# A change to a kernel

A Trainium2 kernel in raw Bass. Each change is traced through the code before it is run; then its result is given, and at the end why.

## The inputs

From the reference program:

~~~python
kernel_name = 'mk_conv_seq_d1_conv_nhwc192_7ff0d2'
~~~

The reference program's inputs, by name, type and shape:

~~~text
x: float32 [16, 64, 64, 192]
L0_conv_g1: float32 [192]
L0_conv_b1: float32 [192]
L0_conv_w_qkv: float32 [192, 576]
L0_conv_b_qkv: float32 [576]
L0_conv_rel_pos: float32 [6, 15, 15]
L0_conv_w_proj: float32 [192, 192]
L0_conv_b_proj: float32 [192]
L0_conv_g2: float32 [192]
L0_conv_b2: float32 [192]
L0_conv_w_mlp1: float32 [192, 768]
L0_conv_b_mlp1: float32 [768]
L0_conv_w_mlp2: float32 [768, 192]
L0_conv_b_mlp2: float32 [192]
~~~

## The kernel

This version passes the check below. Parts that the changes do not touch are left out, as marked.

~~~python
from contextlib import ExitStack
import numpy as np
import concourse.bass as bass
from concourse import mybir
F32 = mybir.dt.float32
F32R = mybir.dt.float32r
ALU = mybir.AluOpType
ACT = mybir.ActivationFunctionType
AX_X = mybir.AxisListType.X
P = 128
B, H, W, C = 16, 64, 64, 192
HEADS, HD, WIN = 6, 32, 8
SHIFT = WIN // 2
WT = WIN * WIN
NWIN = W // WIN
T = WIN * W
NT = T // P
G = B * H // WIN
GPI = H // WIN
CB = C - P
HID = 4 * C
NH1 = HID // P
# ... lines 23 to 29 stand in the diff
            return ctx.enter_context(nc.sbuf_tensor(name, shape, dt))
        def sem(name):
# ... lines 32 to 50 stand in the diff
        b1_col = sb("b1_col", [P, NH1])
        bias_hid = sb("bias_hid", [P, NH1])
        bproj_all = sb("bproj_all", [P, C])
        b2_all = sb("b2_all", [P, C])
        rel_sb = sb("rel_sb", [P, HEADS, 4 * WT])
        mask_sb = sb("mask_sb", [P, 2, 4 * WT])
        bias_att = sb("bias_att", [P, 2, HEADS, 4 * WT])
        mhalf = sb("mhalf", [P, NT])
        xin = sb("xin", [P, NT, C])
        xres = sb("xres", [P, NT, C])
        stats = sb("stats", [P, 2, NT, 6])
        mv = sb("mv", [P, 2, NT, 2])
        veps = sb("veps", [P, 2, NT])
        rstd = sb("rstd", [P, 2, NT])
        xn = sb("xn", [P, 2, NT, 2 * P])
        hA_hi = sb("hA_hi", [P, T], F32R)
        hA_lo = sb("hA_lo", [P, T], F32R)
        hB = sb("hB", [P, T], F32R)
        mA_hi = sb("mA_hi", [P, T], F32R)
        mA_lo = sb("mA_lo", [P, T], F32R)
        mB = sb("mB", [P, T], F32R)
        qT = sb("qT", [P, 2, T])
        kT = sb("kT", [P, 2, T])
        vt = sb("vt", [P, NT, C])
        prob = sb("prob", [P, HEADS, 4 * WT])
# ... lines 76 to 86 stand in the diff
        prep_mm = sem("prep_mm")
        prep_bias = sem("prep_bias")
        prep_att = sem("prep_att")
        prep_half = sem("prep_half")
        passed = sem("passed")
        x_in = sem("x_in")
# ... lines 93 to 95 left out
        ln_rstd = [sem("ln1_rstd"), sem("ln2_rstd")]
        ln_norm = [sem("ln1_norm"), sem("ln2_norm")]
        ln_dup = [sem("ln1_dup"), sem("ln2_dup")]
        xres_set = sem("xres_set")
        x2b_set = sem("x2b_set")
        turned = [sem("turned1"), sem("turned2")]
        hi_set = [sem("hi1_set"), sem("hi2_set")]
        lo_set = [sem("lo1_set"), sem("lo2_set")]
# ... lines 104 to 109 stand in the diff
        s_max = sem("s_max")
        s_less = sem("s_less")
        p_exp = sem("p_exp")
        p_sum = sem("p_sum")
# ... lines 114 to 130 stand in the diff
        tiles_of_half = half_rows // P
        def half_at(g, half):
            at = (g >> 3) * (2 * GPI) + ((2 * (g & 7) + 1 + half) & (2 * GPI - 1))
            return at if isinstance(g, int) else nc.s_assert_within(at, 0, 2 * GPI * B - 1)
        def after(eng, s, value):
            if isinstance(value, int) and value <= 0:
                return
            eng.wait_ge(s, value)
        def wait_alone(eng, s, value):
            eng.wait_ge(s, value)
            if not isinstance(value, int):
                eng.sem_inc(passed, 1)
        def ww_cols(ap):
            rows = ap.rearrange("p (i c) -> p i c", c=W)
            regular = rows[:, :, SHIFT:W - SHIFT].rearrange("p i (w j) -> p w i j", j=WIN)
            ends = rows.rearrange("p i (h j) -> p i h j", j=SHIFT)
            wrapped = ends[:, :, 0:2 * NWIN:2 * NWIN - 1, :]
            return regular, wrapped
        def win_cols(ap):
            wins = ap.rearrange("p (w i j) -> p w i j", w=NWIN, j=WIN)
            regular = wins[:, 0:NWIN - 1]
            wrapped = wins[:, NWIN - 1].rearrange("p i (h j) -> p i h j", j=SHIFT)
            return regular, wrapped
        block = ctx.enter_context(nc.Block())
# ... lines 155 to 160 stand in the diff
                        xin[:, half * tiles_of_half:(half + 1) * tiles_of_half, :],
                        x_halves[half_at(g, half)].rearrange("(t p) c -> p t c", p=P),
                    ).then_inc(x_in, 16)
# ... lines 164 to 170 stand in the diff
                    ).then_inc(y_out, 16)
            load(0)
            for dst, src in (
# ... lines 174 to 180 stand in the diff
            with sp.Fori(0, G - 2) as g:
                load(g + 2)
                store(g)
            store(G - 2)
            store(G - 1)
            sp.wait_ge(y_out, 32 * G)
        @block.tensor
        def _(pe):
            def mm(dst, lhs, rhs, first=True, last=True):
                return pe.matmul(dst, lhs, rhs, start=first, stop=last)
            def prep():
                pe.wait_ge(consts_in, 12 * 16)
                col = 0
# ... lines 194 to 204 stand in the diff
            def turn(g, n, bank_a, bank_b):
                pe.wait_ge(ln_dup[n], g + 1)
                for part, bank in ((0, bank_a), (1, bank_b)):
                    for t in range(NT):
# ... lines 209 to 338 stand in the diff
                    src_r, src_w = ww_cols(bank)
                    dst_r, dst_w = win_cols(dst[:])
                    act.copy(dst_r, src_r)
                    act.copy(dst_w, src_w).then_inc(hi_set[0], 1)
                for m in range(3):
                    act.wait_ge(qk_mm, 3 * g + 1 + m)
                    if m < 2:
                        act.activation((qT, kT)[m][:, 0, :], qk_bank[m], ACT.Identity,
                                       bias=bias_qkv[:, m:m + 1]).then_inc(qk_set, 1)
                    else:
                        act.activation(qT[0:CB, 1, :], qk_bank[m][0:CB, :], ACT.Identity,
                                       bias=bias_qkv[0:CB, m:m + 1])
# ... lines 351 to 385 stand in the diff
                                    (2 * P + CB, 3 * C, 1.0)):
# ... lines 387 to 392 stand in the diff
                                    (2 * P + CB, 3 * C, 1.0)):
                        dve.tensor_scalar(raw_qkv[:, n, a:b], raw_qkv[:, n, a:b], lncol[:, n:n + 1], s,
                                          ALU.mult, ALU.mult)
                    last = dve.tensor_scalar(raw_w1[:, n, :], raw_w1[:, n, :], lncol[:, 4 + n:5 + n], None,
                                             ALU.mult)
                last.then_inc(prep_w, 1)
# ... lines 399 to 407 stand in the diff
                                  ALU.mult).then_inc(prep_bias, 1)
                for kind in range(2):
                    for h in range(HEADS):
                        last = dve.tensor_tensor(bias_att[:, kind, h, :], rel_sb[:, h, :],
                                                 mask_sb[:, kind, :], ALU.add)
                last.then_inc(prep_att, 1)
            def moments(g, n, src):
                for t in range(NT):
                    last = dve.bn_stats(stats[:, n, t, :], src[:, t, :])
                last.then_inc(ln_stats[n], 1)
                wait_alone(dve, ln_stats[n], g + 1)
# ... lines 419 to 442 stand in the diff
                    dve.wait_ge(proj_mm, 2 * g + 1 + n)
                    dve.tensor_tensor(x2[:, 2 * n:2 * n + 2, :], xres[:, 2 * n:2 * n + 2, :],
                                      pj_bank[n][:, 0:2 * C].rearrange("p (t c) -> p t c", c=C),
# ... lines 446 to 452 stand in the diff
                last.then_inc(lo_set[0], 1)
                dve.wait_ge(hi_set[0], 2 * g + 2)
# ... lines 455 to 484 stand in the diff
                    dve.reciprocal(prec[:, rows], psum_[:, rows]).then_inc(p_rec, 1)
            def mlp_lo(g):
                dve.wait_ge(hi_set[1], 2 * g + 1)
# ... lines 488 to 573 stand in the diff
        j = (j + SHIFT) % WIN
    return i.ravel(), j.ravel()
def _places():
    iq = np.zeros((P, 4 * WT), np.int64)
    jq, ik, jk, wrap = iq.copy(), iq.copy(), iq.copy(), np.zeros((P, 4 * WT), bool)
    for tp in range(2):
        for tt in range(2):
            for w in range(2):
                last = 4 * tt + 2 * tp + w == NWIN - 1
                i, j = _token("wrapped" if last else "regular")
# ... lines 584 to 588 left out
def _lay_out(inputs):
# ... lines 590 to 595 left out
        return np.stack([v[:P], np.concatenate([v[P:], v[P:]])], 1)
    order = np.concatenate([np.arange(0, P), np.arange(C, C + P), np.arange(P, C), np.arange(C + P, 2 * C),
                            np.arange(2 * C, 3 * C)])
    bq = a[p + "b_qkv"][order]
    zeros = np.zeros(CB, f)
    bqkv = np.stack([bq[0:P], bq[P:2 * P], bq[2 * P:3 * P], bq[2 * C:2 * C + P],
# ... lines 602 to 608 stand in the diff
    c = np.ascontiguousarray
    return {
        "x": c(a["x"]), "wqkv": two_parts(a[p + "w_qkv"][:, order]), "bqkv": c(bqkv), "ln": c(ln),
        "rel": c(rel), "mask": c(mask), "wproj": two_parts(a[p + "w_proj"]), "bproj": c(a[p + "b_proj"]),
        "w1": two_parts(a[p + "w_mlp1"]), "b1": c(a[p + "b_mlp1"].reshape(NH1, P).T),
# ... lines 614 to 629 stand in the diff
~~~

## The check

Each version is built for the chip and then run in the instruction-level simulator with its race detector on. The run must end, and the outputs must be finite and agree with the reference within bounds. A version can fail by a data race, a semaphore race, a deadlock, NaN or inf, wrong values, a read of memory that it has not written, or a refusal by the build. The simulator fills memory that was never written with NaN and refuses most reads of bytes that still belong to an earlier tile.

## Change 1, to the kernel above

~~~diff
--- before.py
+++ after.py
@@ -23,7 +23,7 @@
 EPS = 1e-5
 QSCALE = HD ** -0.5
 MASKED = -1e30
-HEAD_AT = [0, 4, 1, 5, 2, 3]
+HEAD_SETS = (slice(0, 4), slice(4, 6))
 def swin_block(nc, x, wqkv, bqkv, ln, rel, mask, wproj, bproj, w1, b1, w2, b2, ident, out):
     with ExitStack() as ctx:
         def sb(name, shape, dt=F32):
@@ -32,19 +32,20 @@
             return ctx.enter_context(nc.semaphore(name))
         scores = ctx.enter_context(nc.psum_tensor("scores", [P, 4, 512], F32))
         ring = ctx.enter_context(nc.psum_tensor("ring", [P, 4, 512], F32))
-        (PT0, PT1, PT2, PV0, PV1, PJ0, PJ1, TA1, TB1, QK0, QK1, QK2, V0, V1,
-         TA2, TB2, H0, H1, H2, H3, H4, H5, Y0, Y1) = [ring[:, i % 4, :] for i in range(24)]
-        qk_bank, v_bank, hid_bank, y_bank = (QK0, QK1, QK2), (V0, V1), (H0, H1, H2, H3, H4, H5), (Y0, Y1)
-        pt_bank, pv_bank, pj_bank = (PT0, PT1, PT2), (PV0, PV1), (PJ0, PJ1)
+        (PV0, PV1, TA1, TB1, PJ0, PJ1, QK0, QK1, QK2, V0, V1, V2, V3, Y0, Y1, Y2, TA2, TB2, Y3,
+         H0, H1, H2, H3, PT0, PT1, PT2, H4, H5) = [ring[:, i % 4, :] for i in range(28)]
+        qk_bank, v_bank, y_bank = (QK0, QK1, QK2), (V0, V1, V2, V3), (Y0, Y1, Y2, Y3)
+        hid_bank, pt_bank, pj_bank = (H0, H1, H2, H3, H4, H5), (PT0, PT1, PT2), (PJ0, PJ1)
         eye = sb("eye", [P, P])
         raw_qkv = sb("raw_qkv", [P, 2, 3 * C])
         raw_w1 = sb("raw_w1", [P, 2, HID])
         lncol = sb("lncol", [P, 8])
-        qkv_hi = sb("qkv_hi", [P, 2, 3 * C], F32R)
-        qkv_lo = sb("qkv_lo", [P, 2, 3 * C], F32R)
+        qkv_w = sb("qkv_w", [P, 2, 2, 3 * C], F32R)
+        qkv_hi, qkv_lo = qkv_w[:, :, 0, :], qkv_w[:, :, 1, :]
         w1_hi = sb("w1_hi", [P, 2, HID], F32R)
         w1_lo = sb("w1_lo", [P, 2, HID], F32R)
-        w2s = sb("w2s", [P, NH1, C])
+        raw_w2 = sb("raw_w2", [P, NH1, C])
+        w2_w = sb("w2_w", [P, NH1, 2, C], F32R)
         wp = sb("wp", [P, 2, C])
         bqkv_col = sb("bqkv_col", [P, 5])
         bias_qkv = sb("bias_qkv", [P, 5])
@@ -76,11 +77,13 @@
         pmax = sb("pmax", [P, HEADS * 4])
         psum_ = sb("psum_", [P, HEADS * 4])
         prec = sb("prec", [P, HEADS * 4])
-        pT = sb("pT", [P, HEADS, 2, P])
+        pT = sb("pT", [P, HEADS, NT, P])
         attT = sb("attT", [P, 2, T])
         x2 = sb("x2", [P, NT, C])
         x2b = sb("x2b", [P, NT, C])
         hid = sb("hid", [P, NH1, T])
+        hid_hi = sb("hid_hi", [P, NH1, T], F32R)
+        hid_lo = sb("hid_lo", [P, NH1, T], F32R)
         yt = sb("yt", [P, NT, C])
         consts_in = sem("consts_in")
         prep_w = sem("prep_w")
@@ -104,6 +107,7 @@
         qk_mm = sem("qk_mm")
         qk_set = sem("qk_set")
         v_mm = sem("v_mm")
+        v_part = sem("v_part")
         v_set = sem("v_set")
         s_mm = sem("s_mm")
         s_biased = sem("s_biased")
@@ -114,17 +118,19 @@
         p_rec = sem("p_rec")
         p_norm = sem("p_norm")
         pt_mm = sem("pt_mm")
-        pt_set = sem("pt_set")
+        pt_set = [sem("pt_set0"), sem("pt_set1")]
+        pt_zero = sem("pt_zero")
         pv_mm = sem("pv_mm")
-        att_set = sem("att_set")
+        att_set = [sem("attA_set"), sem("attB_set")]
         proj_mm = sem("proj_mm")
         x2_set = sem("x2_set")
         hid_mm = sem("hid_mm")
         hid_set = sem("hid_set")
+        hid_split = [sem("hid_hi_set"), sem("hid_lo_set")]
         y_mm = sem("y_mm")
+        y_part = sem("y_part")
         y_set = sem("y_set")
         y_out = sem("y_out")
-        N_CONST = 14
         half_rows = SHIFT * W
         x_halves = x.rearrange("b (r i) w c -> (b r) (i w) c", i=SHIFT)
         out_halves = out.rearrange("b (r i) w c -> (b r) (i w) c", i=SHIFT)
@@ -155,6 +161,7 @@
         @block.sync
         def _(sp):
             def load(g):
+                after(sp, ln_norm[0], g)
                 after(sp, xres_set, g)
                 for half in range(2):
                     sp.dma_start(
@@ -164,7 +171,7 @@
             def store(g):
                 for half in range(2):
                     at = half_at(g, half)
-                    wait_alone(sp, y_set, 2 * g + 1 + half)
+                    wait_alone(sp, y_set, NT * g + 2 * (half + 1))
                     sp.dma_start(
                         out_halves[at].rearrange("(t p) c -> p t c", p=P),
                         yt[:, half * tiles_of_half:(half + 1) * tiles_of_half, :],
@@ -174,7 +181,7 @@
                 (lncol[:], ln), (raw_qkv[:], wqkv), (bqkv_col[:], bqkv), (eye[:], ident),
                 (rel_sb[:], rel), (mask_sb[:], mask), (wp[:], wproj),
                 (bproj_all[:], bproj.partition_broadcast(P)), (raw_w1[:], w1), (b1_col[:], b1),
-                (w2s[:], w2), (b2_all[:], b2.partition_broadcast(P)),
+                (raw_w2[:], w2), (b2_all[:], b2.partition_broadcast(P)),
             ):
                 sp.dma_start(dst, src).then_inc(consts_in, 16)
             load(1)
@@ -194,11 +201,11 @@
                 for m, (a, n, at) in enumerate(((0, P, 0), (P, P, 0), (2 * P, CB, 0), (2 * P + CB, CB, CB),
                                                 (2 * C, P, 0), (2 * C + P, CB, 0))):
                     col = m if m < 3 else m - 1
-                    dst = PT0[at:at + n, col:col + 1]
+                    dst = TA1[at:at + n, col:col + 1]
                     mm(dst, raw_qkv[:, 0, a:a + n], lncol[:, 2:3], True, False)
                     mm(dst, raw_qkv[0:CB, 1, a:a + n], lncol[0:CB, 3:4], False, True)
                 for m in range(NH1):
-                    dst = PT1[:, m:m + 1]
+                    dst = TB1[:, m:m + 1]
                     mm(dst, raw_w1[:, 0, m * P:(m + 1) * P], lncol[:, 6:7], True, False)
                     last = mm(dst, raw_w1[0:CB, 1, m * P:(m + 1) * P], lncol[0:CB, 7:8], False, True)
                 last.then_inc(prep_mm, 1)
@@ -209,130 +216,178 @@
                         last = pe.transpose(bank[:, t * P:(t + 1) * P],
                                             xn[:, n, t, part * P:(part + 1) * P], eye[:])
                     last.then_inc(turned[n], 1)
-            def product(dst, w_hi, w_lo, cols, a_hi, a_lo, b, g, n, wait):
-                if wait:
-                    pe.wait_ge(hi_set[n], 2 * g + 2)
+            def product(dst, w_hi, w_lo, m, a_hi, a_lo, b):
+                cols = slice(m * P, (m + 1) * P)
                 mm(dst, w_hi[:, 0, cols], a_hi, True, False)
                 mm(dst, w_lo[:, 0, cols], a_hi, False, False)
-                if wait:
-                    pe.wait_ge(lo_set[n], 2 * g + 1)
                 mm(dst, w_hi[:, 0, cols], a_lo, False, False)
-                if wait:
-                    pe.wait_ge(lo_set[n], 2 * g + 2)
                 mm(dst, w_hi[:, 1, cols], b, False, False)
                 return mm(dst, w_lo[:, 1, cols], b, False, True)
+            def turn1(g):
+                after(pe, hid_set, NH1 * (g - 1))
+                turn(g, 0, TA1, TB1)
+            def v_tile(t):
+                cols, at = slice(2 * C, 3 * C), slice(t * P, (t + 1) * P)
+                both = v_bank[t][:, 0:2 * C]
+                mm(both, hA_hi[:, at], qkv_w[:, 0, :, cols], True, False)
+                mm(both, hB[:, at], qkv_w[:, 1, :, cols], False, False)
+                return mm(both[:, 0:C], hA_lo[:, at], qkv_hi[:, 0, cols], False, True)
+            def score_part(heads, tt, w):
+                for tp in range(2):
+                    for h in heads:
+                        ww = 4 * tt + 2 * tp + w
+                        r = h % 4
+                        rows = slice(HD * r, HD * (r + 1))
+                        at = (h // 4) * 4 * WT + (2 * tt + w) * WT
+                        last = mm(scores[WT * tp:WT * (tp + 1), r, at:at + WT],
+                                  qT[rows, h // 4, ww * WT:(ww + 1) * WT],
+                                  kT[rows, h // 4, ww * WT:(ww + 1) * WT])
+                return last
             def front(g):
-                pe.wait_ge(att_set, g) if not isinstance(g, int) or g > 0 else None
-                turn(g, 0, TA1, TB1)
-                after(pe, x2_set, 2 * g)
+                pe.wait_ge(hi_set[0], 2 * g + 2)
+                pe.wait_ge(lo_set[0], 2 * g + 2)
                 for m in range(3):
                     if m == 2:
-                        pe.wait_ge(lo_set[0], 2 * g + 1)
-                    product(qk_bank[m], qkv_hi, qkv_lo, slice(m * P, (m + 1) * P),
-                            hA_hi[:], hA_lo[:], hB[:], g, 0, m == 0).then_inc(qk_mm, 1)
-                cols = slice(2 * C, 3 * C)
-                for v in range(2):
-                    if v == 1:
-                        pe.wait_ge(qk_set, 3 * g + 1)
-                    for u in range(2):
-                        t = slice((2 * v + u) * P, (2 * v + u + 1) * P)
-                        dst = v_bank[v][:, u * C:(u + 1) * C]
-                        mm(dst, hA_hi[:, t], qkv_hi[:, 0, cols], True, False)
-                        mm(dst, hA_hi[:, t], qkv_lo[:, 0, cols], False, False)
-                        mm(dst, hA_lo[:, t], qkv_hi[:, 0, cols], False, False)
-                        mm(dst, hB[:, t], qkv_hi[:, 1, cols], False, False)
-                        last = mm(dst, hB[:, t], qkv_lo[:, 1, cols], False, True)
-                    last.then_inc(v_mm, 1)
+                        after(pe, x2_set, 2 * g - 1)
+                    product(qk_bank[m], qkv_hi, qkv_lo, m, hA_hi[:], hA_lo[:], hB[:]).then_inc(qk_mm, 1)
+                after(pe, x2_set, 2 * g)
+                v_tile(0).then_inc(v_mm, 1)
+                pe.wait_ge(qk_set, 3 * g + 2)
                 after(pe, s_biased, 2 * g)
-                pe.wait_ge(qk_set, 3 * g + 2)
-                for heads in ((0, 1, 2, 3), (4, 5)):
-                    if heads[0] == 4:
-                        pe.wait_ge(qk_set, 3 * g + 3)
-                    for tt in range(2):
-                        for w in range(2):
-                            for tp in range(2):
-                                for h in heads:
-                                    ww = 4 * tt + 2 * tp + w
-                                    r = h % 4
-                                    rows = slice(HD * r, HD * (r + 1))
-                                    at = (h // 4) * 4 * WT + (2 * tt + w) * WT
-                                    last = mm(scores[WT * tp:WT * (tp + 1), r, at:at + WT],
-                                              qT[rows, h // 4, ww * WT:(ww + 1) * WT],
-                                              kT[rows, h // 4, ww * WT:(ww + 1) * WT])
-                    last.then_inc(s_mm, 1)
-            def back(g):
-                for n, u in enumerate((2, 0, 1)):
-                    if n < 2:
-                        after(pe, hid_set, 6 * (g - 1) + 5 + n)
-                    else:
-                        after(pe, y_set, 2 * (g - 1) + 1)
-                    pe.wait_ge(p_norm, 2 * g + (1 if n == 0 else 2))
+                score_part((0, 1, 2, 3), 0, 0)
+                score_part((0, 1, 2, 3), 0, 1)
+                v_tile(1).then_inc(v_mm, 1)
+                score_part((0, 1, 2, 3), 1, 0)
+                score_part((0, 1, 2, 3), 1, 1).then_inc(s_mm, 1)
+                v_tile(2).then_inc(v_mm, 1)
+                pe.wait_ge(qk_set, 3 * g + 3)
+                v_tile(3).then_inc(v_mm, 1)
+            def front_end(g):
+                pe.wait_ge(s_biased, 2 * g + 1)
+                for t in range(NT):
+                    last = score_part((4, 5), t // 2, t % 2)
+                last.then_inc(s_mm, 1)
+            def turn_probs(g):
+                after(pe, hid_set, NH1 * (g - 1) + 3)
+                for n in range(3):
+                    pe.wait_ge(p_norm, 2 * g + 1 + n // 2)
                     for v in range(2):
                         for tt in range(2):
                             last = pe.transpose(
                                 pt_bank[n][:, (2 * v + tt) * P:(2 * v + tt + 1) * P],
-                                prob[:, 2 * u + v, tt * 2 * WT:(tt + 1) * 2 * WT], eye[:])
+                                prob[:, 2 * n + v, tt * 2 * WT:(tt + 1) * 2 * WT], eye[:])
                     last.then_inc(pt_mm, 1)
-                after(pe, y_set, 2 * g)
-                for n, u in enumerate((2, 0, 1)):
-                    wait_alone(pe, pt_set, 3 * g + 1 + n)
+            def back(g):
+                for heads, n in ((range(4), 2), (range(4, HEADS), 3)):
+                    pe.wait_ge(pt_set[0], 3 * g + n)
+                    wait_alone(pe, pt_set[1], 3 * g + n)
+                    if n == 2:
+                        pe.wait_ge(v_set, NT * g + NT)
                     for t in range(NT):
-                        for v in range(2):
-                            for w in range(2):
-                                h = HEAD_AT[2 * u + v]
-                                keys = slice(WT * w, WT * (w + 1))
-                                at = (h // 4) * 4 * WT + t * WT
-                                last = mm(pv_bank[w][HD * (h % 4):HD * (h % 4 + 1), at:at + WT],
-                                          vt[keys, t, h * HD:(h + 1) * HD],
-                                          pT[keys, 2 * u + v, t // 2, (t % 2) * WT:(t % 2 + 1) * WT])
+                        for h in heads:
+                            last = mm((PV0, PV1)[h // 4][HD * (h % 4):HD * (h % 4 + 1), t * P:(t + 1) * P],
+                                      vt[:, t, h * HD:(h + 1) * HD], pT[:, h, t, :])
                 last.then_inc(pv_mm, 1)
-                pe.wait_ge(att_set, g + 1)
+            def project(g):
                 for n in range(2):
                     for u in range(2):
                         t = slice((2 * n + u) * P, (2 * n + u + 1) * P)
                         dst = pj_bank[n][:, u * C:(u + 1) * C]
+                        pe.wait_ge(att_set[0], g + 1)
                         mm(dst, attT[:, 0, t], wp[:, 0, :], True, False)
+                        pe.wait_ge(att_set[1], g + 1)
                         last = mm(dst, attT[0:CB, 1, t], wp[0:CB, 1, :], False, True)
                     last.then_inc(proj_mm, 1)
-            def mlp(g, next_front=True):
-                if next_front:
-                    pe.wait_ge(qk_set, 3 * g + 6)
-                turn(g, 1, TA2, TB2)
-                if next_front:
-                    pe.wait_ge(v_set, 2 * g + 4)
+            def y_tile(g, t):
+                at = slice(t * P, (t + 1) * P)
+                both = y_bank[t][:, 0:2 * C]
+                pe.wait_ge(hid_split[0], NH1 * g + NH1)
                 for m in range(NH1):
-                    if m >= 4:
-                        pe.wait_ge(hid_set, 6 * g + m - 3)
-                    product(hid_bank[m], w1_hi, w1_lo, slice(m * P, (m + 1) * P),
-                            mA_hi[:], mA_lo[:], mB[:], g, 1, m == 0).then_inc(hid_mm, 1)
-                for n in range(2):
-                    pe.wait_ge(hid_set, 6 * g + 6)
-                    for u in range(2):
-                        t = slice((2 * n + u) * P, (2 * n + u + 1) * P)
-                        dst = y_bank[n][:, u * C:(u + 1) * C]
-                        for m in range(NH1):
-                            last = mm(dst, hid[:, m, t], w2s[:, m, :], m == 0, m == NH1 - 1)
-                    last.then_inc(y_mm, 1)
+                    mm(both, hid_hi[:, m, at], w2_w[:, m, :, :], m == 0, False)
+                pe.wait_ge(hid_split[1], NH1 * g + NH1)
+                for m in range(NH1):
+                    last = mm(both[:, 0:C], hid_lo[:, m, at], w2_w[:, m, 0, :], False, m == NH1 - 1)
+                last.then_inc(y_mm, 1)
+            def mlp2(g, front_ran):
+                if front_ran:
+                    for t in range(NT - 1):
+                        pe.wait_ge(v_set, NT * g + 2 * NT + t + 1)
+                        y_tile(g, t)
+                        if t == 0:
+                            front_end(g + 2)
+                    pe.wait_ge(v_set, NT * g + 3 * NT)
+                else:
+                    pe.wait_ge(x2_set, 2 * g + 4)
+                    for t in range(NT - 1):
+                        y_tile(g, t)
+                pe.wait_ge(y_set, NT * g + 1)
+                turn(g + 1, 1, TA2, TB2)
+                pe.wait_ge(y_set, NT * g + 2)
+                y_tile(g, NT - 1)
+            def mlp1(g, woven):
+                after(pe, y_set, NT * g - 1)
+                pe.wait_ge(hi_set[1], 2 * g + 1)
+                cols = slice(0, P)
+                mm(H0, w1_hi[:, 0, cols], mA_hi[:], True, False)
+                mm(H0, w1_lo[:, 0, cols], mA_hi[:], False, False)
+                pe.wait_ge(hi_set[1], 2 * g + 2)
+                pe.wait_ge(lo_set[1], 2 * g + 1)
+                mm(H0, w1_hi[:, 0, cols], mA_lo[:], False, False)
+                pe.wait_ge(lo_set[1], 2 * g + 2)
+                mm(H0, w1_hi[:, 1, cols], mB[:], False, False)
+                mm(H0, w1_lo[:, 1, cols], mB[:], False, True).then_inc(hid_mm, 1)
+                for m in range(1, NH1):
+                    if m == 3:
+                        after(pe, y_set, NT * g)
+                    if m == 4:
+                        if woven:
+                            turn_probs(g + 1)
+                        pe.wait_ge(hid_set, NH1 * g + 4)
+                    if m == 5 and woven:
+                        pe.wait_ge(pt_set[0], 3 * g + 4)
+                        wait_alone(pe, pt_set[1], 3 * g + 4)
+                    product(hid_bank[m], w1_hi, w1_lo, m, mA_hi[:], mA_lo[:], mB[:]).then_inc(hid_mm, 1)
             prep()
             pe.wait_ge(prep_bias, 1)
             pe.wait_ge(prep_w, 1)
+            turn1(0)
             front(0)
+            front_end(0)
+            turn_probs(0)
             back(0)
+            turn1(1)
+            project(0)
             front(1)
-            mlp(0)
+            front_end(1)
+            turn(0, 1, TA2, TB2)
+            mlp1(0, True)
             with pe.Fori(1, G - 1) as g:
                 back(g)
+                turn1(g + 1)
+                project(g)
                 front(g + 1)
-                mlp(g)
+                mlp2(g - 1, True)
+                mlp1(g, True)
             back(G - 1)
-            mlp(G - 1, False)
+            project(G - 1)
+            mlp2(G - 2, False)
+            mlp1(G - 1, False)
+            for t in range(NT):
+                if t == NT - 1:
+                    pe.wait_ge(y_set, NT * (G - 1) + 2)
+                y_tile(G - 1, t)
         @block.scalar
         def _(act):
+            def copy_probs(g):
+                for n in range(3):
+                    act.wait_ge(pt_mm, 3 * g + 1 + n)
+                    act.copy(pT[0:WT, 2 * n:2 * n + 2, :, 0:WT].rearrange("p h t q -> p (h t) q"),
+                             pt_bank[n][0:WT, :].rearrange("p (x q) -> p x q", q=WT)).then_inc(pt_set[0], 1)
             def back(g):
-                for n, u in enumerate((2, 0, 1)):
-                    act.wait_ge(pt_mm, 3 * g + 1 + n)
-                    act.copy(pT[:, 2 * u:2 * u + 2].rearrange("p h t q -> p (h t q)"),
-                             pt_bank[n][:, :]).then_inc(pt_set, 1)
+                act.wait_ge(pv_mm, g + 1)
+                for dst, src in zip(ww_cols(attT[0:CB, 1, :]), win_cols(PV1[0:CB, :])):
+                    last = act.activation(dst, src, ACT.Identity, bias=bias_qkv[0:CB, 4:5])
+                last.then_inc(att_set[1], 1)
             def front(g):
                 for n, (bank, dst) in enumerate(((TA1, hA_hi), (TB1, hB))):
                     act.wait_ge(turned[0], 2 * g + 1 + n)
@@ -351,35 +406,49 @@
                         act.activation(kT[0:CB, 1, :], qk_bank[m][CB:P, :], ACT.Identity,
                                        bias=bias_qkv[CB:P, m:m + 1]).then_inc(qk_set, 1)
             def exps(g):
-                for n, hs in enumerate((slice(4, 6), slice(0, 4))):
+                for n, hs in enumerate(HEAD_SETS):
                     act.wait_ge(s_less, 2 * g + 1 + n)
                     act.activation(prob[:, hs], prob[:, hs], ACT.Exp).then_inc(p_exp, 1)
-            def mlp(g):
+            def mlp1(g, woven):
                 for n, (bank, dst) in enumerate(((TA2, mA_hi), (TB2, mB))):
                     act.wait_ge(turned[1], 2 * g + 1 + n)
                     act.copy(dst[:], bank).then_inc(hi_set[1], 1)
+                after(act, y_mm, NT * g)
+                def high(m):
+                    act.wait_ge(hid_set, NH1 * g + m + 1)
+                    act.copy(hid_hi[:, m, :], hid[:, m, :]).then_inc(hid_split[0], 1)
                 for m in range(NH1):
-                    act.wait_ge(hid_mm, 6 * g + 1 + m)
+                    if m == 4 and woven:
+                        copy_probs(g + 1)
+                    act.wait_ge(hid_mm, NH1 * g + 1 + m)
                     act.activation(hid[:, m, :], hid_bank[m], ACT.Gelu,
                                    bias=bias_hid[:, m:m + 1]).then_inc(hid_set, 1)
+                    if m < 4:
+                        high(m)
+                high(4)
+                high(5)
             act.wait_ge(prep_bias, 1)
+            act.wait_ge(pt_zero, 1)
             front(0)
             exps(0)
+            copy_probs(0)
             back(0)
             front(1)
-            mlp(0)
             exps(1)
+            mlp1(0, True)
             with act.Fori(1, G - 1) as g:
                 back(g)
                 front(g + 1)
-                mlp(g)
                 exps(g + 1)
+                mlp1(g, True)
             back(G - 1)
-            mlp(G - 1)
+            mlp1(G - 1, False)
         @block.vector
         def _(dve):
             def prep():
                 dve.memset(mhalf[:], -0.5).then_inc(prep_half, 1)
+                dve.memset(pT[:].bitcast(mybir.dt.uint32), 0).then_inc(pt_zero, 1)
+                dve.wait_ge(pt_zero, 1)
                 dve.wait_ge(consts_in, 12 * 16)
                 for n in range(2):
                     for a, b, s in ((0, P, QSCALE), (P, 2 * P, 1.0), (2 * P, 2 * P + CB, QSCALE),
@@ -387,6 +456,7 @@
                         dve.tensor_scalar(qkv_hi[:, n, a:b], raw_qkv[:, n, a:b], lncol[:, n:n + 1], s,
                                           ALU.mult, ALU.mult)
                     dve.tensor_scalar(w1_hi[:, n, :], raw_w1[:, n, :], lncol[:, 4 + n:5 + n], None, ALU.mult)
+                dve.tensor_copy(w2_w[:, :, 0, :], raw_w2[:])
                 dve.wait_ge(prep_mm, 1)
                 for n in range(2):
                     for a, b, s in ((0, P, QSCALE), (P, 2 * P, 1.0), (2 * P, 2 * P + CB, QSCALE),
@@ -399,9 +469,10 @@
                 dve.wait_ge(prep_w, 1)
                 dve.tensor_tensor(qkv_lo[:], raw_qkv[:], qkv_hi[:], ALU.subtract)
                 dve.tensor_tensor(w1_lo[:], raw_w1[:], w1_hi[:], ALU.subtract)
-                dve.tensor_tensor(bias_qkv[:, 0:4], PT0[:, 0:4], bqkv_col[:, 0:4], ALU.add)
-                dve.tensor_tensor(bias_qkv[0:CB, 4:5], PT0[0:CB, 4:5], bqkv_col[0:CB, 4:5], ALU.add)
-                dve.tensor_tensor(bias_hid[:], PT1[:, 0:NH1], b1_col[:], ALU.add).then_inc(prep_w, 1)
+                dve.tensor_tensor(w2_w[:, :, 1, :], raw_w2[:], w2_w[:, :, 0, :], ALU.subtract)
+                dve.tensor_tensor(bias_qkv[:, 0:4], TA1[:, 0:4], bqkv_col[:, 0:4], ALU.add)
+                dve.tensor_tensor(bias_qkv[0:CB, 4:5], TA1[0:CB, 4:5], bqkv_col[0:CB, 4:5], ALU.add)
+                dve.tensor_tensor(bias_hid[:], TB1[:, 0:NH1], b1_col[:], ALU.add).then_inc(prep_w, 1)
                 dve.wait_ge(prep_w, 2)
                 dve.tensor_scalar(bias_qkv[:, 0:1], bias_qkv[:, 0:1], QSCALE, None, ALU.mult)
                 dve.tensor_scalar(bias_qkv[0:CB, 2:3], bias_qkv[0:CB, 2:3], QSCALE, None,
@@ -419,24 +490,29 @@
                 for t in range(NT):
                     last = dve.bn_aggr(mv[:, n, t, :], stats[:, n, t, :])
                 last.then_inc(ln_mv[n], 1)
-            def ln1(g):
+            def normalise(g, n, src):
+                after(dve, turned[n], 2 * g)
+                dve.wait_ge(ln_rstd[n], g + 1)
+                for t in range(NT):
+                    last = dve.tensor_scalar(xn[:, n, t, 0:C], src[:, t, :], mv[:, n, t, 0:1],
+                                             rstd[:, n, t:t + 1], ALU.subtract, ALU.mult)
+                last.then_inc(ln_norm[n], 1)
+                dve.wait_ge(ln_norm[n], g + 1)
+                dve.tensor_copy(xn[:, n, :, C:2 * P], xn[:, n, :, P:C]).then_inc(ln_dup[n], 1)
+            def moments1(g):
                 dve.wait_ge(x_in, 32 * g + 32)
                 moments(g, 0, xin)
+            def copy_probs(g):
+                for n in range(3):
+                    dve.wait_ge(pt_mm, 3 * g + 1 + n)
+                    dve.tensor_copy(pT[WT:P, 2 * n:2 * n + 2, :, WT:P].rearrange("p h t q -> p (h t) q"),
+                                    pt_bank[n][WT:P, :].rearrange("p (x q) -> p x q", q=WT)).then_inc(pt_set[1], 1)
             def back(g):
                 dve.wait_ge(pv_mm, g + 1)
-                for part, rows in ((0, P), (1, CB)):
-                    plain_r, plain_w = ww_cols(attT[0:rows, part, :])
-                    for w in range(2):
-                        src = pv_bank[w][0:rows, part * 4 * WT:(part + 1) * 4 * WT].rearrange(
-                            "p (t i j) -> p t i j", t=NT, j=WIN)
-                        bias = bias_qkv[0:rows, 3 + part:4 + part]
-                        n = NT - w
-                        last = dve.tensor_scalar(plain_r[:, w:NWIN - 1:2], src[:, 0:n], bias, None, ALU.add)
-                        if w == 1:
-                            last = dve.tensor_scalar(
-                                plain_w, src[:, NT - 1].rearrange("p i (h j) -> p i h j", j=SHIFT),
-                                bias, None, ALU.add)
-                last.then_inc(att_set, 1)
+                for dst, src in zip(ww_cols(attT[:, 0, :]), win_cols(PV0)):
+                    last = dve.tensor_scalar(dst, src, bias_qkv[:, 3:4], None, ALU.add)
+                last.then_inc(att_set[0], 1)
+            def residual(g):
                 after(dve, x2b_set, g)
                 dve.wait_ge(xres_set, g + 1)
                 for n in range(2):
@@ -446,7 +522,7 @@
                                       ALU.add).then_inc(x2_set, 1)
                 dve.wait_ge(x2_set, 2 * g + 2)
                 moments(g, 1, x2)
-            def front(g):
+            def low1(g):
                 dve.wait_ge(hi_set[0], 2 * g + 1)
                 for (d, s, h) in zip(win_cols(hA_lo[:]), ww_cols(TA1), win_cols(hA_hi[:])):
                     last = dve.tensor_tensor(d, s, h, ALU.subtract)
@@ -455,30 +531,32 @@
                 for (d, s, h) in zip(win_cols(hB[CB:P, :]), ww_cols(TB1[CB:P, :]), win_cols(hB[CB:P, :])):
                     last = dve.tensor_tensor(d, s, h, ALU.subtract)
                 last.then_inc(lo_set[0], 1)
+            def values(g, t):
+                dve.wait_ge(v_mm, NT * g + 1 + t)
+                dve.tensor_copy(vt[:, t, :], v_bank[t][:, 0:C]).then_inc(v_part, 1)
+                dve.wait_ge(v_part, NT * g + 1 + t)
+                dve.tensor_tensor(vt[:, t, :], vt[:, t, :], v_bank[t][:, C:2 * C], ALU.add).then_inc(v_set, 1)
+            def prob_rows(n):
+                hs = HEAD_SETS[n]
+                rows = slice(hs.start * 4, hs.stop * 4)
+                p3 = prob[:, hs, :].rearrange("p h (w k) -> p (h w) k", k=WT)
+                return rows, p3
+            def biased(g, n):
+                last_row = ((g & 7) + 1) >> 3
+                src = (scores[:, 0:4, 0:4 * WT], scores[:, 0:2, 4 * WT:8 * WT])[n]
+                dve.wait_ge(s_mm, 2 * g + 1 + n)
+                dve.tensor_tensor(prob[:, HEAD_SETS[n], :], src, bias_att[:, last_row, HEAD_SETS[n], :],
+                                  ALU.add).then_inc(s_biased, 1)
+            def less_max(g, n):
+                rows, p3 = prob_rows(n)
+                dve.wait_ge(s_biased, 2 * g + 1 + n)
+                dve.tensor_reduce(pmax[:, rows], p3, AX_X, ALU.max).then_inc(s_max, 1)
+                dve.wait_ge(s_max, 2 * g + 1 + n)
+                dve.tensor_tensor(p3, p3, pmax[:, rows].unsqueeze(2).broadcast_to([P, rows.stop - rows.start, WT]),
+                                  ALU.subtract).then_inc(s_less, 1)
+            def sums(g):
                 for n in range(2):
-                    dve.wait_ge(v_mm, 2 * g + 1 + n)
-                    dve.tensor_copy(vt[:, 2 * n:2 * n + 2, :].rearrange("p t c -> p (t c)"),
-                                    v_bank[n][:, 0:2 * C]).then_inc(v_set, 1)
-            def softmax(g):
-                last_row = ((g & 7) + 1) >> 3
-                for n, (src, hs) in enumerate((
-                    (scores[:, 2:4, 0:4 * WT], slice(4, 6)),
-                    (scores[:, 0:2, :].rearrange("p b (s k) -> p (b s) k", s=2), slice(0, 4)),
-                )):
-                    dve.wait_ge(s_mm, 2 * g + 1 + n)
-                    dve.tensor_tensor(prob[:, hs, :], src, bias_att[:, last_row, hs, :],
-                                      ALU.add).then_inc(s_biased, 1)
-                    rows = slice(hs.start * 4, hs.stop * 4)
-                    p3 = prob[:, hs, :].rearrange("p h (w k) -> p (h w) k", k=WT)
-                    dve.wait_ge(s_biased, 2 * g + 1 + n)
-                    dve.tensor_reduce(pmax[:, rows], p3, AX_X, ALU.max).then_inc(s_max, 1)
-                    dve.wait_ge(s_max, 2 * g + 1 + n)
-                    dve.tensor_tensor(p3, p3, pmax[:, rows].unsqueeze(2).broadcast_to([P, rows.stop - rows.start, WT]),
-                                      ALU.subtract).then_inc(s_less, 1)
-            def sums(g):
-                for n, hs in enumerate((slice(4, 6), slice(0, 4))):
-                    rows = slice(hs.start * 4, hs.stop * 4)
-                    p3 = prob[:, hs, :].rearrange("p h (w k) -> p (h w) k", k=WT)
+                    rows, p3 = prob_rows(n)
                     dve.wait_ge(p_exp, 2 * g + 1 + n)
                     dve.tensor_reduce(psum_[:, rows], p3, AX_X, ALU.add).then_inc(p_sum, 1)
                     dve.wait_ge(p_sum, 2 * g + 1 + n)
@@ -488,86 +566,117 @@
                 dve.tensor_tensor(mA_lo[:], TA2, mA_hi[:], ALU.subtract).then_inc(lo_set[1], 1)
                 dve.wait_ge(hi_set[1], 2 * g + 2)
                 dve.tensor_tensor(mB[CB:P, :], TB2[CB:P, :], mB[CB:P, :], ALU.subtract).then_inc(lo_set[1], 1)
-            def result(g):
-                dve.wait_ge(x2b_set, g + 1)
-                after(dve, y_out, 32 * g)
-                for n in range(2):
-                    dve.wait_ge(y_mm, 2 * g + 1 + n)
-                    dve.tensor_tensor(yt[:, 2 * n:2 * n + 2, :], x2b[:, 2 * n:2 * n + 2, :],
-                                      y_bank[n][:, 0:2 * C].rearrange("p (t c) -> p t c", c=C),
-                                      ALU.add).then_inc(y_set, 1)
+            def result(g, t):
+                if t == 0:
+                    dve.wait_ge(x2b_set, g + 1)
+                    after(dve, y_out, 32 * g)
+                dve.wait_ge(y_mm, NT * g + 1 + t)
+                dve.tensor_tensor(yt[:, t, :], x2b[:, t, :], y_bank[t][:, 0:C], ALU.add).then_inc(y_part, 1)
+                dve.wait_ge(y_part, NT * g + 1 + t)
+                dve.tensor_tensor(yt[:, t, :], yt[:, t, :], y_bank[t][:, C:2 * C], ALU.add).then_inc(y_set, 1)
+            def steps(g, first=False, last=False, x_after=True):
+                back(g)
+                if not last:
+                    low1(g + 1)
+                residual(g)
+                if last:
+                    normalise(g, 1, x2)
+                else:
+                    values(g + 1, 0)
+                    normalise(g, 1, x2)
+                    values(g + 1, 1)
+                    biased(g + 1, 0)
+                    values(g + 1, 2)
+                    values(g + 1, 3)
+                    less_max(g + 1, 0)
+                    biased(g + 1, 1)
+                    less_max(g + 1, 1)
+                if not first:
+                    result(g - 1, 0)
+                    result(g - 1, 1)
+                if not last:
+                    sums(g + 1)
+                if x_after and not last:
+                    moments1(g + 2)
+                if not first:
+                    result(g - 1, 2)
+                mlp_lo(g)
+                if not first:
+                    result(g - 1, 3)
+                if x_after and not last:
+                    normalise(g + 2, 0, xin)
+                if not last:
+                    copy_probs(g + 1)
             prep()
-            ln1(0)
-            front(0)
+            moments1(0)
+            normalise(0, 0, xin)
+            low1(0)
+            for t in range(NT):
+                values(0, t)
             dve.wait_ge(prep_att, 1)
-            softmax(0)
+            for n in range(2):
+                biased(0, n)
+                less_max(0, n)
+            moments1(1)
             sums(0)
-            ln1(1)
-            back(0)
-            front(1)
-            mlp_lo(0)
-            softmax(1)
-            sums(1)
-            result(0)
-            with dve.Fori(1, G - 1) as g:
-                ln1(g + 1)
-                back(g)
-                front(g + 1)
-                mlp_lo(g)
-                softmax(g + 1)
-                sums(g + 1)
-                result(g)
-            back(G - 1)
-            mlp_lo(G - 1)
-            result(G - 1)
+            normalise(1, 0, xin)
+            copy_probs(0)
+            steps(0, first=True)
+            with dve.Fori(1, G - 2) as g:
+                steps(g)
+            steps(G - 2, x_after=False)
+            steps(G - 1, last=True)
+            for t in range(NT):
+                result(G - 1, t)
         @block.gpsimd
         def _(pool):
-            def normalise(g, n, src):
+            def scale(g, n):
                 wait_alone(pool, ln_mv[n], g + 1)
                 pool.tensor_scalar(veps[:, n, :], mv[:, n, :, 1], EPS, None, ALU.add).then_inc(ln_eps[n], 1)
                 pool.wait_ge(ln_eps[n], g + 1)
                 pool.tensor_tensor(rstd[:, n, :], veps[:, n, :], mhalf[:], ALU.pow).then_inc(ln_rstd[n], 1)
-                after(pool, turned[n], 2 * g)
-                wait_alone(pool, ln_rstd[n], g + 1)
-                for t in range(NT):
-                    last = pool.tensor_scalar(xn[:, n, t, 0:C], src[:, t, :], mv[:, n, t, 0:1],
-                                              rstd[:, n, t:t + 1], ALU.subtract, ALU.mult)
-                last.then_inc(ln_norm[n], 1)
-                wait_alone(pool, ln_norm[n], g + 1)
-                pool.tensor_copy(xn[:, n, :, C:2 * P], xn[:, n, :, P:C]).then_inc(ln_dup[n], 1)
             def keep_x(g):
+                pool.wait_ge(x_in, 32 * g + 32)
                 after(pool, x2_set, 2 * g)
                 pool.tensor_tensor(xres[:], xin[:], bproj_all[:].unsqueeze(1).broadcast_to([P, NT, C]),
                                    ALU.add).then_inc(xres_set, 1)
             def keep_x2(g):
-                after(pool, y_set, 2 * g)
+                after(pool, y_set, NT * g)
                 pool.tensor_tensor(x2b[:], x2[:], b2_all[:].unsqueeze(1).broadcast_to([P, NT, C]),
                                    ALU.add).then_inc(x2b_set, 1)
             def probs(g):
-                for n, hs in enumerate((slice(4, 6), slice(0, 4))):
+                for n, hs in enumerate(HEAD_SETS):
                     rows = slice(hs.start * 4, hs.stop * 4)
                     p3 = prob[:, hs, :].rearrange("p h (w k) -> p (h w) k", k=WT)
                     pool.wait_ge(p_rec, 2 * g + 1 + n)
                     pool.tensor_tensor(p3, p3, prec[:, rows].unsqueeze(2).broadcast_to([P, rows.stop - rows.start, WT]),
                                        ALU.mult).then_inc(p_norm, 1)
+            def low(g):
+                for m in range(NH1):
+                    pool.wait_ge(hid_split[0], NH1 * g + m + 1)
+                    pool.tensor_tensor(hid_lo[:, m, :], hid[:, m, :], hid_hi[:, m, :],
+                                       ALU.subtract).then_inc(hid_split[1], 1)
             pool.wait_ge(prep_half, 1)
-            normalise(0, 0, xin)
+            scale(0, 0)
             pool.wait_ge(consts_in, 12 * 16)
             keep_x(0)
+            scale(1, 0)
             probs(0)
-            normalise(1, 0, xin)
-            normalise(0, 1, x2)
-            keep_x2(0)
-            keep_x(1)
-            probs(1)
-            with pool.Fori(1, G - 1) as g:
-                normalise(g + 1, 0, xin)
-                normalise(g, 1, x2)
-                keep_x2(g)
+            with pool.Fori(0, G - 2) as g:
+                scale(g, 1)
                 keep_x(g + 1)
                 probs(g + 1)
-            normalise(G - 1, 1, x2)
+                scale(g + 2, 0)
+                keep_x2(g)
+                low(g)
+            scale(G - 2, 1)
+            keep_x(G - 1)
+            probs(G - 1)
+            keep_x2(G - 2)
+            low(G - 2)
+            scale(G - 1, 1)
             keep_x2(G - 1)
+            low(G - 1)
 def _token(win_kind):
     i, j = np.meshgrid(np.arange(WIN), np.arange(WIN), indexing="ij")
     if win_kind == "wrapped":
@@ -602,7 +711,7 @@
                      np.concatenate([bq[2 * C + P:], zeros])], 1)
     ln = np.concatenate([two_cols(a[p + n]) for n in ("g1", "b1", "g2", "b2")], 1)
     iq, jq, ik, jk, wrap = _places()
-    rel = a[p + "rel_pos"][HEAD_AT][:, iq - ik + WIN - 1, jq - jk + WIN - 1].transpose(1, 0, 2)
+    rel = a[p + "rel_pos"][:, iq - ik + WIN - 1, jq - jk + WIN - 1].transpose(1, 0, 2)
     across_cols = wrap & ((jq < SHIFT) != (jk < SHIFT))
     across_rows = (iq < SHIFT) != (ik < SHIFT)
     mask = np.stack([across_cols, across_cols | across_rows], 1).astype(f) * f(MASKED)
@@ -614,16 +723,13 @@
         "w2": c(a[p + "w_mlp2"].reshape(NH1, P, C).transpose(1, 0, 2)), "b2": c(a[p + "b_mlp2"]),
         "ident": np.eye(P, dtype=f),
     }
-def build(shapes):
+def kernel(**inputs):
     import concourse.bacc as bacc
-    nc = bacc.Bacc("TRN2", target_bir_lowering=False, num_devices=1)
-    args = {k: nc.dram_tensor(f"in_{k}", s, F32, kind="ExternalInput").ap() for k, s in shapes.items()}
-    args["out"] = nc.dram_tensor("out", (B, H, W, C), F32, kind="ExternalOutput").ap()
-    swin_block(nc, **args)
-    return nc
-def kernel(**inputs):
     from concourse.bass_utils import run_bass_kernel_spmd
     arrays = _lay_out(inputs)
-    nc = build({k: v.shape for k, v in arrays.items()})
+    nc = bacc.Bacc("TRN2", target_bir_lowering=False, num_devices=1)
+    args = {k: nc.dram_tensor(f"in_{k}", v.shape, F32, kind="ExternalInput").ap() for k, v in arrays.items()}
+    out = nc.dram_tensor("out", (B, H, W, C), F32, kind="ExternalOutput").ap()
+    swin_block(nc, out=out, **args)
     r = run_bass_kernel_spmd(nc, [{f"in_{k}": v for k, v in arrays.items()}], core_ids=[0])
     return r.results[0]["out"]
~~~

### Trace

1. The diff, hunk by hunk:
   - Constants: `HEAD_AT` becomes `HEAD_SETS`.
   - PSUM: 28 names share `ring[:, i % 4, :]`.
   - SBUF: `qkv_w`, `raw_w2`, `w2_w`, `hid_hi` and `hid_lo` are new; `pT` has NT planes per head.
   - Semaphores: `v_part`, `pt_zero`, `hid_split` and `y_part` are new; `pt_set` and `att_set` become pairs.
   - SP: `load` also waits on `ln_norm[0]`, and `store` counts four `y_set` per step.
   - PE: `turn1`, `v_tile`, `score_part`, `front`, `front_end`, `turn_probs`, `back`, `project`, `y_tile`, `mlp2` and `mlp1`, with a new prologue, loop and tail.
   - ACT: half of the `pT` copies, the PV1 evacuation, and `hid_hi`.
   - DVE: `pT` memset, `w2_w` preparation, LN normalisation moved in, `values`, `biased`, `less_max`, and the `steps` schedule.
   - Pool: `scale`, `low` and a new loop.
   - Host: `rel` without the head permutation; `build` merged into `kernel`.

2. Constants: T=512, NT=4, NH1=6, G=128. Does SBUF still fit? In bytes per partition, constants through `bias_att` and `mhalf` come to 70280. Then `xin`/`xres` add 6144, statistics 320, `xn` 8192, the six h/m tiles 12288, `qT`/`kT` 8192, `vt` 3072, `prob` 6144, row statistics 288, `pT` 12288, `attT` 4096, `x2`/`x2b` 6144, the three hidden tiles 36864 and `yt` 3072. The sum is 177384, about 173 KiB, under the roughly 208 KiB usable.

3. Bank map, by list index modulo 4:
   - bank 0: PV0, PJ0, QK2, V3, TA2, H1, PT1
   - bank 1: PV1, PJ1, V0, Y0, TB2, H2, PT2
   - bank 2: TA1, QK0, V1, Y1, Y3, H3, H4
   - bank 3: TB1, QK1, V2, Y2, H0, PT0, H5

4. Steady loop, trip g. Is each handover closed?
   - PT0/PT1 to PV0: `pt_set` of both copiers at 3g+2. PT2 to PV1: 3g+3.
   - H4/H5 to TA1/TB1: `turn1(g+1)` waits `hid_set` 6g, all six of step g-1.
   - PV to PJ: `att_set[0]`, then `att_set[1]`.
   - TA1/TB1 to QK0/QK1: `hi_set` and `lo_set` at 2(g+1)+2.
   - PJ0 to QK2: `x2_set` 2(g+1)-1. PJ1 to V0: 2(g+1).
   - QK0/QK1 to V1/V2: `qk_set` +2. QK2 to V3: +3.
   - V0..V2 to Y0..Y2: in `mlp2(g-1)`, `v_set` 4g+5, 4g+6 and 4g+7.
   - V3 to TA2: `pe.wait_ge(v_set, NT * g + 3 * NT)`, which is 4g+8 here. Y0 to TB2: `y_set` +1. Y1 to Y3: +2.
   - Y2 to H0: `y_set` 4g-1. Y3 to H3: 4g. H0..H2 to PT: `hid_set` 6g+3. PT0 to H5: `pt_set` 3g+4.
   
   The loop body is ordered on every bank.

5. Does the prologue carry the same waits? It runs `front(1)`, `front_end(1)`, `turn(0, 1, TA2, TB2)`, `mlp1(0, True)`; no `mlp2` precedes this `turn`. `front(1)` ends with `v_tile(3).then_inc(v_mm, 1)`, which leaves V3 of step 1 in bank 0. `front_end(1)` waits `s_biased` ≥ 3. `turn` waits only `ln_dup[1]` ≥ 1, then transposes into TA2, bank 0.

6. Which DVE work do those two waits cover? `steps(0, first=True)` runs `values(1, 0)`, `normalise(0, 1, x2)`, `values(1, 1)`, `biased(1, 0)`, `values(1, 2)`, `values(1, 3)`. The `ln_dup[1]` increment is in `normalise`, and the third `s_biased` increment is in `biased(1, 0)`. Both precede `values(1, 3)`, which reads V3 twice. No PE wait between `v_tile(3)` and the TA2 transposes names `v_set`. ACT's `exps(1)` does wait for `s_less`, but PE first depends on that through `hi_set[1]` in `mlp1(0)`, after the transposes. PE may therefore write bank 0 while DVE reads it, or before. The Trainium skill's PSUM page says a TensorE write and a VectorE read of one bank and quadrant must be semaphore-guarded. This is an unordered pair in the first step.

7. TB2 (bank 1) against V0 of step 1: `values(1, 0)` precedes `normalise`, so `ln_dup[1]` orders it. H0 (bank 3) against V2: `hi_set[1]` follows `exps(1)`, which follows `less_max(1, 0)`, after `values(1, 2)`. Both close; only TA2 is open.

8. Do SP and DVE progress in later trips? SP runs `load(0)`, `load(1)`, then trip 0: `load(2)`, `store(0)`; trip 1: `load(3)`. `store(0)` waits `y_set` 2, then 4. DVE `steps(1)` gives `result(0, 0)` and `result(0, 1)`, so `y_set` is 2, then `moments1(3)` waits `x_in` ≥ 128, which needs `load(3)`. `result(0, 2)` and `result(0, 3)` come after `moments1(3)`. SP thus waits for `y_set` 4 and DVE for `x_in` 128. No line breaks this cycle, so step 1 also hangs, later than step 6.

9. Remaining places, briefly.
   - Scores: the head 4-5 columns follow `s_biased` 2g+1, and the next heads 0-3 follow 2g+2. Ordered.
   - `pT`: the memset zeros the off-diagonal blocks; ACT waits `pt_zero`, DVE waits it too, and each copies one 64-partition block. Every byte is written before `back` reads.
   - Accumulation: `both` opens with start over 384 columns, and `hA_lo` adds to columns 0:192 of that bank. One open group per bank.
   - `hid`: ACT waits `y_mm` 4g before overwriting, and those tiles waited `hid_split[1]`, so Pool has read it.
   - `xin`: `load` waits both readers, `ln_norm[0]` and `xres_set`.
   - Pool's `low` and `scale` touch SBUF only.

10. Two faults stand. The TA2 write against the V3 read is unordered in the code itself, whatever the timing, and falls within the prologue and `steps(0)`. The SP/DVE cycle is certain as well, but is reached only in `steps(1)`, after those accesses have happened. With the race detector on, the forecast is that the bank 0 conflict is met first, with the hang as the alternative if it goes unreported.

Verdict before the run: it fails with a data race (chance of passing: 3 in 100).

### Result

The version failed with a data race.

~~~text
PsumBankConflict: PSUM bank conflict (core 0): PE WRITE(ring) and the earlier DVE READ(ring) both use PSUM bank 4, partitions 0-31, and nothing orders them: the earlier instruction is DVE instruction #123 and engine PE is only synchronized with DVE instructions through #120.
Prior Instruction I-1442 : DVE TensorCopy wait:S[v_mm]>=8 out=[dt.float32@vt_set+576:[[768, 128], [1, 192]]] in=[dt.float32@ring_set:[[2048, 128], [1, 192]]]  update:S[v_part]++1
Current Instruction I-443 :  PE Matmult wait:S[ln2_dup]>=1 out=[dt.float32@ring_set:[[2048, 128], [1, 128]]] in=[dt.float32@eye_set:[[128, 128], [1, 128]], dt.float32@xn_set+1024:[[2048, 128], [1, 128]]] start_tensor_calc=True stop_tensor_calc=True is_transpose=True tile_size=(128, 128) tile_position=(0, 0) 
~~~

## Trying a fix

Steps 5 and 6 found it: prior I-1442 is `values(1, 3)`, after `v_mm` 8; current I-443 is the `TA2` transpose, after only `ln2_dup` 1. The prologue needs `v_set` 8. Step 8's SP/DVE cycle needs `moments1(g + 2)` after `result(g - 1, 3)`.

~~~diff
--- before.py
+++ after.py
@@ -360,4 +360,5 @@
             front(1)
             front_end(1)
+            pe.wait_ge(v_set, 2 * NT)
             turn(0, 1, TA2, TB2)
             mlp1(0, True)
@@ -597,6 +598,4 @@
                 if not last:
                     sums(g + 1)
-                if x_after and not last:
-                    moments1(g + 2)
                 if not first:
                     result(g - 1, 2)
@@ -605,4 +604,5 @@
                     result(g - 1, 3)
                 if x_after and not last:
+                    moments1(g + 2)
                     normalise(g + 2, 0, xin)
                 if not last:
~~~

The eighth `v_set` increment follows the last V3 read, and `front_end(1)` stands before the new wait, so `values(1, 3)` can finish. In `steps(1)`, `y_set` now reaches 4 before `x_in` 128 is awaited, so `store(0)` releases `load(3)`. Neither `mlp_lo` nor the last results need `moments1(g + 2)`. The remaining risk is another fault in the later loop trips that the early stop hid; a pass is likely. Chance of passing: 79 in 100.

The patched version passed the check.

The run confirms both hunks together, on the simulator and not on a chip; neither was tested alone. The wait cures the race. "after only `ln2_dup` 1" is false: PE also waited `s_biased` 3. "`front_end(1)` stands before the new wait, so `values(1, 3)` can finish" gives the wrong reason: the DVE wait before it, in `biased(1, 0)`, is for `s_mm` 3, which `front(1)` raises; `front_end(1)` raises `s_mm` to 4, which only `biased(1, 1)` awaits, after `values(1, 3)`. The cycle's "needs" is too strong: SP could issue `load(g + 3)` before `store(g)`. The reorder cures the cycle, but gives up taking `moments1(g + 2)` before DVE waits for the last two results.

## Why change 1 failed

The deciding rule is the message's, and the skill's PSUM page says the same: TensorE and VectorE accesses to one bank and quadrant need a semaphore. Before the change, `mlp` held the `qk_set` and `v_set` waits, and the prologue called it too; TA2 then followed QK1 in its bank. A run on a chip can go wrong: an overlap raises `PSUM_COLLISION`, and an early transpose would overwrite V3 before it is read (not run).

The second fault, read from the code, goes by queue order: a wait holds back all that stands behind it in its queue, so two queues must not each wait for what the other has queued behind its wait.

The trace in hindsight. The forecast of the race was right. Steps 5 and 6 decided it: V3 and TA2 share bank 0 of `ring` (the message's PSUM bank 4, behind the four banks of `scores`), and the two waits reach only as far as `biased(1, 0)`.

Step 9 is false in "`load` waits both readers": `xin` has three readers, `bn_stats` in `moments` too. It is covered, since `normalise` waits `ln_rstd`, which follows the moments. Step 4's "PT0/PT1 to PV0" is a bank handover for PT1 only: PT0 is bank 3 and hands over to H5, as the same step lists.

The SP/DVE cycle of step 8 recounts correctly: `moments1(3)` needs `x_in` ≥ 128, while `store(0)` needs `y_set` 4. The failing run stopped earlier, so no run showed that hang. The patched version lacks it: all four results of step 0 precede `moments1(3)`.

To carry over. When a rewritten pipeline reuses PSUM banks under several names, check each prologue handover against the waits in the loop, since a wait inside a helper that the prologue skips is lost there.
